# A change to a kernel

A Trainium2 kernel in Tile. Each change is traced through the code before it is run; then its result is given, and at the end why.

## The inputs

From the reference program:

~~~python
kernel_name = 'mk_gnn_resnorm_d2_gnn_r8_4030f5'
~~~

The reference program's inputs, by name, type and shape:

~~~text
x: float32 [12500, 32]
src: int32 [400000]
dst: int32 [400000]
edge_attr_16: float32 [400000, 16]
edge_attr_3: float32 [400000, 3]
L0_gnn_g1: float32 [32, 160]
L0_gnn_mu1: float32 [5, 3]
L0_gnn_sigma1: float32 [5, 3]
L0_gnn_root1: float32 [32, 32]
L0_gnn_b1: float32 [32]
L0_gnn_gam1: float32 [32]
L0_gnn_bet1: float32 [32]
L0_gnn_g2: float32 [32, 160]
L0_gnn_mu2: float32 [5, 3]
L0_gnn_sigma2: float32 [5, 3]
L0_gnn_root2: float32 [32, 32]
L0_gnn_b2: float32 [32]
L0_gnn_gam2: float32 [32]
L0_gnn_bet2: float32 [32]
L0_gnn_gs: float32 [32, 32]
L0_gnn_mus: float32 [1, 3]
L0_gnn_sigmas: float32 [1, 3]
L0_gnn_roots: float32 [32, 32]
L0_gnn_bs: float32 [32]
L0_gnn_gams: float32 [32]
L0_gnn_bets: float32 [32]
L1_gnn_Wf1: float32 [80, 64]
L1_gnn_bf1: float32 [64]
L1_gnn_Wf2: float32 [64, 64]
L1_gnn_bf2: float32 [64]
L1_gnn_Wn1: float32 [64, 64]
L1_gnn_bn1: float32 [64]
L1_gnn_Wn2: float32 [64, 32]
L1_gnn_bn2: float32 [32]
~~~

## The kernel

This version passes the check below. Parts that the changes do not touch are left out, as marked.

~~~python
from contextlib import ExitStack
import concourse.bass as bass
import concourse.tile as tile
from concourse import mybir
from concourse.bass import ds
from concourse.masks import make_identity
from concourse._compat import with_exitstack
F32 = mybir.dt.float32
F16 = mybir.dt.float16
F8 = mybir.dt.float8e4
I32 = mybir.dt.int32
AF = mybir.ActivationFunctionType
# ... lines 13 to 16 left out
P = 128
NN = 12500
NE = 400000
NT = 98
NP = NT * P
NWIN = NP + P
NCOL = NE // P
NCH = 105
# ... lines 25 to 38 left out
BT = 14
NBT = NT // BT
DONE = object()
def run(*gens):
    gens = [g for g in gens if g is not None]
    while gens:
        gens = [g for g in gens if next(g, DONE) is not DONE]
# ... lines 46 to 48 left out
def few(gen, n, after=0):
    for _ in range(after):
        yield
    for _ in range(n):
        if next(gen, DONE) is DONE:
            return
        yield
@with_exitstack
def gnn_kernel(ctx: ExitStack, tc: tile.TileContext, I, out, dbg=None):
    nc = tc.nc
    dbg = dbg or {}
    nch = dbg.get("nch", NCH)
# ... lines 61 to 67 left out
    y1d = nc.dram_tensor("y1d", (NWIN, 65), F32).ap()
# ... lines 69 to 71 left out
    d1d = nc.dram_tensor("d1d", (P, NT, 65), F32).ap()
# ... lines 73 to 75 left out
    r1d = nc.dram_tensor("r1d", (P, NT, 65), F32).ap()
    x1d = nc.dram_tensor("x1d", (NWIN, 64), F16).ap()
    ident = ctile([P, P], F32, "ident")
    make_identity(nc, ident)
    ident16 = ctile([P, P], F16, "ident16")
    nc.vector.tensor_copy(ident16, ident)
# ... lines 82 to 90 left out
    nc.vector.tensor_single_scalar(pm, iota_p[:, 0:1], NN - (NT - 1) * P + 0.5, op=ALU.is_lt)
    ones_r = ctile([1, P], F32, "ones_r")
# ... lines 93 to 101 left out
    def zero_scr(c):
        v = scr[c].rearrange("(p b a) f -> p b (a f)", p=P, b=7)
        for b in range(7):
            nc.sync.dma_start(v[:, b, :], zt)
            yield
    def zero_table(d):
        v = d.rearrange("(p a) f -> p (a f)", p=P)
        n = v.shape[1]
        k = max(j for j in range(1, zt.shape[1] + 1) if n % j == 0)
        nc.sync.dma_start(v.rearrange("p (b k) -> p b k", k=k), zt[:, None, 0:k].to_broadcast([P, n // k, k]))
    def load_kernels():
        o = 0
        for m, s in (("mu1", "sigma1"), ("mus", "sigmas"), ("mu2", "sigma2")):
            k = I[m].shape[0] * 3
            nc.sync.dma_start(mu[:, o:o + k], I[m].rearrange("k d -> (k d)").partition_broadcast(P))
            nc.sync.dma_start(sg[:, o:o + k], I[s].rearrange("k d -> (k d)").partition_broadcast(P))
# ... lines 118 to 131 left out
    def load_node_weights():
        for t, o, s in ((gam1, 0, "gam1"), (gam1, 32, "gams"), (bet1, 0, "bet1"), (bet1, 32, "bets"),
                        (gam2, 0, "gam2"), (bet2, 0, "bet2")):
            nc.sync.dma_start(t[:, o:o + 32], I[s].partition_broadcast(P))
        for q in range(4):
            nc.sync.dma_start(rw2[32 * q:32 * q + 32, q, :], I["root2"])
        nc.sync.dma_start(b2b, I["b2"].partition_broadcast(P))
        for k in range(5):
            o, e = 32 * k, 32 * k + 32
            while o < e:
                n = min(e, (o // 80 + 1) * 80) - o
                r = o - 32 * k
                nc.sync.dma_start(gt2[o % 80:o % 80 + n, o // 80, :], I["g2"][r:r + n, 32 * k:32 * k + 32])
                o += n
    def base_reg(c, eng):
        return nc.values_load(base_i[0:1, c:c + 1], engines=[eng], min_val=0, max_val=NN - 1,
                              skip_runtime_bounds_check_because="node numbers are below the number of nodes")
    def put_rows(dram, c, rows):
        nc.gpsimd.dma_start(dram[ds(base_reg(c, ET.Pool), P), :], rows, accum_op=ALU.add)
    class Conv:
# ... lines 152 to 168 left out
        def rows(self, c):
            blk = self.blks[c]
            ix = self.wp.tile([P, 2, NG], F16, tag="ix", name=f"ix{c}")
            nc.scalar.copy(ix.rearrange("p w s -> p s w"), blk[:, :, 11:13])
            yield
            pt = self.pp.tile([2 * NG, P], F16, tag="misc", name=f"pt{c}", bufs=2)
# ... lines 175 to 177 left out
            nc.scalar.copy(it, pt)
# ... lines 179 to 185 left out
        def make_hots(self, g):
# ... lines 187 to 193 left out
            nc.vector.tensor_scalar(ot[:, 2], self.dqs.pop(g), 0.0, None, op0=ALU.is_equal, saturate=False)
# ... lines 195 to 206 left out
        def store_hots(self, g):
            c, u = divmod(g, 7)
            nc.sync.dma_start(hot[c // MC][u][:, c % MC], self.hots.pop(g))
        def load_hot(self, g):
            if g < 7 * nch:
# ... lines 212 to 226 left out
        def within(self, g, k):
            return k < 7 * nch and not (self.make and g < 7 * nch - 7 <= k)
        def units(self):
            for g in range(7 * nch):
                if not self.make:
                    self.load_hot(g + HL)
                fresh = g == 0 or self.make and g == 7 * nch - 7
# ... lines 234 to 248 left out
                if g == 7 * nch - 1:
# ... lines 250 to 254 left out
        def products(self, g):
            c, u = divmod(g, 7)
            blk, nf, n = self.blks[c], self.nf, self.no
            px = self.pxs.pop(g)
# ... lines 259 to 272 left out
            nc.scalar.copy(hl[:, 0], og)
# ... lines 274 to 278 left out
        def scatter(self, g):
# ... lines 280 to 284 left out
            if self.make:
                dh, og = self.dhs.pop(g), self.ogs.pop(g)
                for t in range(7):
                    nc.tensor.matmul(ps, dh[:, t, :], og[:, t, :], start=(u == 0 and t == 0),
                                     stop=(u == 6 and t == 6))
            else:
                ot, (og, hl) = self.hots.pop(g), self.ogs.pop(g)
                for t in range(7):
                    for l in range(2):
                        nc.tensor.matmul(ps, ot[:, 2, t, :], hl[:, l, t * self.nw:(t + 1) * self.nw],
                                         start=(u == 0 and t == 0 and l == 0), stop=(u == 6 and t == 6 and l == 1))
            if u == 6:
                ss = self.wp.tile([P, self.nw], F32, tag="ss", name=f"ss{n}_{c}")
                nc.scalar.copy(ss, self.pss.pop(c))
                self.sss[c] = ss
        def tail(self, c):
            ss, gk, n = self.sss.pop(c), self.gk, self.no
            st = self.wp.tile([gk, 2, P], F32, tag="st", name=f"st{n}_{c}")
            for h in range(2):
                pst = self.pp.tile([gk, P], F32, tag="misc", name=f"pst{n}_{c}_{h}", bufs=2 if self.make else 3)
                nc.tensor.transpose(pst, ss[:, gk * h:gk * h + gk], ident)
                yield
                nc.scalar.copy(st[:, h, :], pst)
            yield
            no = self.gt.shape[2]
            nw = no + (1 if self.count else 0)
            py = self.pp.tile([P, nw], F32, tag="misc", name=f"py{n}_{c}", bufs=2 if self.make else 3)
            for h in range(2):
                nc.tensor.matmul(py[:, 0:no], st[:, h, :], self.gt[:, h, :], start=(h == 0), stop=(h == 1),
                                 skip_group_check=True)
            if self.count:
                nc.tensor.matmul(py[:, no:], ident, ss[:, 32 * self.nf:], start=False, stop=True, skip_group_check=True)
                if c > 0:
                    nc.tensor.matmul(py[0:1, :], sel[:, c - 1:c], self.last, start=False, stop=True,
                                     skip_group_check=True)
            yield
            yo = self.wp.tile([P, nw], F32, tag="yo", name=f"yo{n}_{c}", bufs=3)
            nc.scalar.copy(yo, py)
            self.last = yo
            self.yos[c] = yo
        def put(self, c):
            if self.make:
                nc.sync.dma_start(self.dram[ds(base_reg(c, ET.SP), P), :], self.yos.pop(c))
            else:
                put_rows(self.dram, c, self.yos.pop(c))
    def first_conv(qp, bp, wp, pp):
        iota_s = ctile([P, NG, JC], F16, "iota_s", qp)
        nc.gpsimd.iota(iota_s, pattern=[[1, NG], [0, JC]], base=0, channel_multiplier=0,
                       allow_small_or_imprecise_dtypes=True)
        wc = ctile([97, 6, 64], F32, "wc", qp)
        nc.gpsimd.memset(wc, 0.0)
        e16t = [ctile([97, 5, P], F32, f"e16{k}", qp) for k in range(2)]
        for e in e16t:
            nc.gpsimd.memset(e[96:97], 1.0)
        smask = ctile([P, NG, JC + 2], F16, "smask", qp)
        nc.gpsimd.memset(smask, 1.0)
        nc.gpsimd.memset(smask[:, :, 0:2], 0.0)
        ohs = [ctile([P, NG, JC + 2], F16, f"oh{k}", qp) for k in range(2)]
        for k in ohs:
            nc.gpsimd.memset(k[:, :, 0:1], 0.0)
        nc.gpsimd.memset(gt1, 0.0)
        nc.gpsimd.memset(rw2, 0.0)
        nc.gpsimd.memset(epst, 1e-5)
        ros = [ctile([P, 4, 65], F32, f"ros{k}", qp) for k in range(2)]
        for r in ros:
            nc.gpsimd.memset(r[:, :, 64:65], 0.0)
        wbd = ctile([P, 4, 64], F32, "rw1", qp)
        nc.gpsimd.memset(wbd, 0.0)
        brow = ctile([1, 4, 64], F32, "rw1b", qp)
        base_f = ctile([1, NCH], F32, "base_f", qp)
        base_m = ctile([P, NCH], F32, "base_m", qp)
        last_m = ctile([P, NCH], F32, "last_m", qp)
        xt = wp.tile([P, NT, 32], F32, tag="sb", name="xt")
        xtab = ctile([P, NT, 64], F16, "xtab", qp)
        bts, e16s, pays, poss = {}, {}, {}, {}
        cv = Conv(wp, pp, xtab, 6, 0, True, gt1, 96, 1, y1d, True, 1, 1)
        cv.ogt = [ctile([P, 7, 193], F32, f"og{k}", qp) for k in range(3)]
        for t in cv.ogt:
            nc.gpsimd.memset(t[:, :, 192:], 1.0)
        def load_wc():
            for j in range(6):
                nc.sync.dma_start(wc[16 * j:16 * j + 16, j, :], I["Wf1"][64:80, :])
# ... lines 367 to 373 stand in the diff
            for h, (w, b) in enumerate((("root1", "b1"), ("roots", "bs"))):
                o = slice(32 * h, 32 * h + 32)
                for q in range(4):
                    nc.sync.dma_start(wbd[32 * q:32 * q + 32, q, o], I[w])
                nc.sync.dma_start(brow[:, :, o],
                                  I[b].rearrange("(a b f) -> a b f", a=1, b=1).to_broadcast([1, 4, 32]))
        def roots():
# ... lines 381 to 400 stand in the diff
            si = bp.tile([P, BW], I32, tag="si", name=f"si{b}")[:, :w]
            nc.sync.dma_start(si, I["src"][:, c0:c0 + w])
            di = bp.tile([P, BW], I32, tag="di", name=f"di{b}")[:, :w]
            nc.sync.dma_start(di, I["dst"][:, c0:c0 + w])
            e3 = bp.tile([P, 3, BW], F32, tag="e3", name=f"e3{b}")[:, :, :w]
            sgi = bp.tile([P, BW], I32, tag="sgi", name=f"sgi{b}")[:, :w]
            sgf = bp.tile([P, BW], F16, tag="sgf", name=f"sgf{b}")[:, :w]
            sgm = bp.tile([P, BW], F32, tag="sgm", name=f"sgm{b}")[:, :w]
            sli = bp.tile([P, BW], I32, tag="sli", name=f"sli{b}")[:, :w]
            ds1 = bp.tile([P, BW, 2], F32, tag="ds1", name=f"ds1{b}")[:, :w, :]
            df = bp.tile([P, BW], F32, tag="df", name=f"df{b}")[:, :w]
            dl = bp.tile([P, BW], F32, tag="dl", name=f"dl{b}")[:, :w]
            q = bp.tile([P, 11, BW], F32, tag="q", name=f"q{b}")[:, :, :w]
            if not b:
                load_kernels()
                nc.sync.dma_start(e3, I["ea3"][:, :, c0:c0 + w])
            bts[b] = (sgf, sgm, ds1, dl, q)
            yield
            nc.vector.tensor_single_scalar(sgi, si, 8, op=ALU.arith_shift_right)
            nc.vector.tensor_single_scalar(sli, si, 255, op=ALU.bitwise_and)
            nc.vector.tensor_copy(sgf, sgi)
            nc.vector.tensor_scalar_add(sgm, sgf, -float(NG))
            nc.vector.tensor_scalar_add(ds1[:, :, 1], sli, 1.0)
            yield
            nc.vector.tensor_copy(df, di)
            nc.vector.tensor_tensor(
                ds1[:, :, 0].rearrange("p (c j) -> p c j", j=JC), df.rearrange("p (c j) -> p c j", j=JC),
                base_m[:, BB[b]:BB[b + 1], None].to_broadcast([P, BB[b + 1] - BB[b], JC]), op=ALU.subtract)
            nc.vector.tensor_scalar(dl, ds1[:, :, 0], 1.0, BIG, op0=ALU.is_lt, op1=ALU.mult)
            nc.vector.tensor_add(dl, dl, ds1[:, :, 0])
            nc.vector.tensor_tensor(
                df.rearrange("p (c j) -> p c j", j=JC), ds1[:, :, 0].rearrange("p (c j) -> p c j", j=JC),
                last_m[:, BB[b]:BB[b + 1], None].to_broadcast([P, BB[b + 1] - BB[b], JC]), op=ALU.is_gt)
            nc.vector.scalar_tensor_tensor(dl, df, BIG, dl, op0=ALU.mult, op1=ALU.add)
            yield
            def squares(k):
                r = []
                for d in range(3):
                    i = 3 * k + d
                    sq = wp.tile([P, BW], F32, tag="sq", name=f"sq{b}_{i}", bufs=5)[:, :w]
                    nc.scalar.activation(sq, e3[:, d, :], AF.Square, bias=nmu[:, i:i + 1])
                    r.append(sq)
                return r
            if not b:
                widths()
                kd = [P, 11, 3, JC]
                d4 = wp.tile(kd, F32, tag="pay", name="d4", bufs=3)
                nc.gpsimd.tensor_add(d4, e3[:, None, :, :].to_broadcast(kd),
                                     nmu.rearrange("p (k d) -> p k d", d=3)[:, :, :, None].to_broadcast(kd))
                nc.gpsimd.tensor_mul(d4, d4, d4)
                nc.gpsimd.tensor_mul(d4, d4, wsc.rearrange("p (k d) -> p k d", d=3)[:, :, :, None].to_broadcast(kd))
                yield
                yield
                yield
                nc.vector.tensor_reduce(q, d4.rearrange("p k d j -> p k j d"), axis=AX.X, op=ALU.add)
                return
            nc.sync.dma_start(e3, I["ea3"][:, :, c0:c0 + w])
            ahead = squares(0)
            yield
            for k in range(11):
                sqs = ahead
                if k < 10:
                    ahead = squares(k + 1)
                for d in range(3):
                    i = 3 * k + d
                    if d == 0:
                        nc.vector.tensor_scalar_mul(q[:, k, :], sqs[d], wsc[:, i:i + 1])
                    else:
                        nc.vector.scalar_tensor_tensor(q[:, k, :], sqs[d], wsc[:, i:i + 1], q[:, k, :],
                                                       op0=ALU.mult, op1=ALU.add)
                yield
        def load_e16(c):
            e16s[c] = e16t[c % 2]
            nc.sync.dma_start(e16s[c][0:96], I["ea16"][c].rearrange("q k p -> k q p"))
        def place(c):
            b, o = batch_of(c)
            sgf, sgm, ds1, dl, q = bts[b]
            nj = CB[c + 1] - CB[c]
            oh = ohs[c % 2]
            nc.vector.tensor_tensor(
                oh[:, :, 2:], sgf[:, None, o:o + JC].to_broadcast([P, NG, JC]),
                iota_s, op=ALU.is_equal)
            pa = pp.tile([P, NG], F32, tag="misc", name=f"pa{c}", bufs=2)
            for j in range(JC):
                nc.tensor.matmul(pa, tri, oh[:, :, 2 + j], start=(j == 0), stop=(j == JC - 1))
            nc.scalar.copy(oh[:, :, 1], pa)
            yield
            sc = wp.tile([P, NG, JC + 2], F16, tag="sc", name=f"sc{c}", bufs=1)
            nc.vector.tensor_tensor_scan(sc.rearrange("p s j -> p (s j)"), smask.rearrange("p s j -> p (s j)"),
                                         oh.rearrange("p s j -> p (s j)"), 0.0, op0=ALU.mult, op1=ALU.add)
            nc.vector.tensor_mul(sc, sc, oh)
            yield
            rk = pp.tile([P, JC], F32, tag="misc", name=f"rk{c}", bufs=2)
            for s in range(NG):
                nc.tensor.matmul(rk, ident16, sc[:, s, 2:], start=(s == 0), stop=(s == NG - 1))
            yield
            m = wp.tile([P, JC], F32, tag="m", name=f"m{c}")
            nc.vector.tensor_max(m[:, :nj], rk[:, :nj], dl[:, o:o + nj])
            nc.vector.tensor_max(mmax[:, :nj], mmax[:, :nj], m[:, :nj])
            nc.vector.tensor_scalar(m[:, :nj], m[:, :nj], float(P), BIG, op0=ALU.is_gt, op1=ALU.mult)
            pf = wp.tile([P, JC], F32, tag="pf", name=f"pf{c}")
            nc.vector.scalar_tensor_tensor(pf[:, :nj], rk[:, :nj], float(NG), sgm[:, o:o + nj],
                                           op0=ALU.mult, op1=ALU.add)
            pos = wp.tile([P, JC], I32, tag="pos", name=f"pos{c}", bufs=3)
            nc.vector.tensor_add(pos[:, :nj], pf[:, :nj], m[:, :nj])
            poss[c] = pos
            yield
        def payload(c):
            b, o = batch_of(c)
            sgf, sgm, ds1, dl, q = bts[b]
            e16 = e16s.pop(c)
            pay = wp.tile([P, JC, PAY], F32, tag="pay", name=f"pay{c}", bufs=3)
            pays[c] = pay
            nc.scalar.activation(pay[:, :, 64:75].rearrange("p j k -> p k j"), q[:, :, o:o + JC], AF.Exp)
            nc.scalar.copy(pay[:, :, 75:77], ds1[:, o:o + JC, :])
            pcs = {}
            for gs in ((0, 1), (2, 3), (4,)):
                for g in gs:
                    pcs[g] = pp.tile([P, 6, 64], F32, tag="pc", name=f"pc{c}_{g}", bufs=2)
                    nc.tensor.matmul(pcs[g], e16[:, g, :], wc, start=True, stop=True)
                yield
                for g in gs:
                    nc.scalar.copy(pay[:, 6 * g:6 * g + 6, 0:64], pcs[g])
            yield
        def scatter(c):
            pay, pos = pays.pop(c), poss.pop(c)
            nj = CB[c + 1] - CB[c]
            prev = []
            for j in range(nj):
                i = nc.gpsimd.indirect_dma_start(
                    out=scr[c], out_offset=bass.IndirectOffsetOnAxis(ap=pos[:, j:j + 1], axis=0),
                    in_=pay[:, j, :], in_offset=None, bounds_check=SL - 1, oob_is_err=False)
                if j == 0:
                    tc.keep_in_program_order(i)
                for r in prev:
                    tc.declare_no_dep(i.ins, r.ins, reason="positions are unique")
                prev.append(i)
        with tc.manual_schedule(engines={ET.PE, ET.DVE, ET.Activation, ET.SP}):
            nc.scalar.preload_act_table_set("natural_log_exp_and_others")
            nc.vector.memset(zt, 0.0)
            nc.vector.memset(ones_r, 1.0)
            nc.vector.memset(ones_m, 1.0)
            nc.vector.memset(mmax, 0.0)
            nc.vector.tensor_copy(ident16, ident)
            nc.vector.tensor_single_scalar(pm, iota_p[:, 0:1], NN - (NT - 1) * P + 0.5, op=ALU.is_lt)
            nc.sync.dma_start(base_i, I["dst"][0:1, :].rearrange("a (c j) -> a c j", j=JC)[:, :, 0])
            first = batch(0)
            next(first)
            load_e16(0)
            run(zero_scr(0), load_wc())
            nc.vector.tensor_copy(base_f, base_i)
            bps = pp.tile([P, NCH], F32, tag="misc", name="bps", bufs=2)
            nc.tensor.matmul(bps, ones_r, base_f, start=True, stop=True)
            nc.vector.tensor_scalar_add(base_m, bps, -1.0)
            nc.vector.memset(last_m[:, nch - 1:], BIG)
            nc.vector.tensor_sub(last_m[:, 0:nch - 1], base_m[:, 1:nch], base_m[:, 0:nch - 1])
            nc.vector.tensor_scalar_add(last_m[:, 0:nch - 1], last_m[:, 0:nch - 1], 1.0)
            nc.vector.tensor_scalar(sel, last_m, iota_p[:, 0:1], None, op0=ALU.is_equal)
# ... lines 559 to 565 stand in the diff
                a = i + 2
                if a + 1 < nch:
                    load_e16(a + 1)
# ... lines 569 to 587 stand in the diff
                    payload(a) if a < nch else None,
# ... lines 589 to 595 stand in the diff
                if 0 <= i - 3 < nch:
                    cv.put(i - 3)
                if i == 0:
                    for b in range(NBT - 1):
                        if ready(b) < nch:
                            m = wp.tile([P, 1], F32, tag="late", name=f"late{b}")
                            nc.vector.tensor_scalar(m, base_m[:, ready(b):ready(b) + 1], BT * P * (b + 1) - 1.5, BIG,
                                                    op0=ALU.is_lt, op1=ALU.mult)
                            nc.vector.tensor_max(mmax[:, 0:1], mmax[:, 0:1], m)
                if i == nch - 1:
                    unfit(wp, pp)
            for b in range(len(early), NBT):
                run(first_block(wp, pp, 2, b))
            nm1.scale(wp, gam1, bet1)
    def nodes(dram):
        return dram[0:NP, :].rearrange("(t p) f -> p t f", p=P)
    def dump(name, t):
        if name in dbg:
            nc.sync.dma_start(dbg[name].rearrange("(t p) f -> p t f", p=P), t)
    def dump_table(name, t):
        if name in dbg:
            nc.sync.dma_start(dbg[name], t[0:NP, :])
    def tiles(b):
        return slice(BT * b, BT * b + BT)
    def rsqrt(pool, a, name):
        sh = list(a.shape)
        r = pool.tile(sh, F32, tag="rsr", name=name + "r")
        nc.scalar.activation(r, a, AF.Ln)
        nc.scalar.activation(r, r, AF.Exp, scale=-0.5)
        t = pool.tile(sh, F32, tag="rst", name=name + "t")
        nc.vector.scalar_tensor_tensor(t, r, -0.5, a, op0=ALU.mult, op1=ALU.mult)
        nc.vector.tensor_mul(t, t, r)
        nc.vector.scalar_tensor_tensor(r, t, 1.5, r, op0=ALU.add, op1=ALU.mult)
        return r
    def ready(b):
        return -(-BT * P * (b + 1) * NCH // NN) + 1
    class Norm:
        def __init__(self, n, name):
            self.n, self.name = n, name
            self.piv = ctile([P, n], F32, name + "p")
            self.tot = ctile([P, 2, n], F32, name + "t")
            self.sc = ctile([P, n], F32, name + "s")
            self.of = ctile([P, n], F32, name + "o")
        def sums(self, pp, z, tag, bufs, name):
            k = 448 // self.n
            t = pp.tile([P, k, self.n], F32, tag=tag, name=self.name + name, bufs=bufs)
            for o in range(0, BT, k):
                nc.tensor.matmul(t, ones_m, z[:, o:o + k, :], start=o == 0, stop=o + k == BT)
            return t
        def total(self, wp, t, out, first):
            r = out if first else wp.tile([P, self.n], F32, tag="nr", name=self.name + "r")
            nc.vector.tensor_reduce(r, t.rearrange("p t f -> p f t"), axis=AX.X, op=ALU.add)
            if not first:
                nc.vector.tensor_add(out, out, r)
        def block(self, wp, pp, tag, bufs, b, z, sq):
            if b == 0:
                t = self.sums(pp, z, tag, bufs, "v")
                yield
                self.total(wp, t, self.piv, True)
                nc.vector.tensor_scalar_mul(self.piv, self.piv, 1.0 / (BT * P))
            nc.vector.tensor_sub(z, z, self.piv[:, None, :].to_broadcast([P, BT, self.n]))
            if b == NBT - 1:
                nc.vector.tensor_scalar_mul(z[:, BT - 1, :], z[:, BT - 1, :], pm)
            nc.scalar.activation(sq, z, AF.Square)
            yield
            ts = [self.sums(pp, v, tag, bufs, f"{b}_{q}") for q, v in enumerate((z, sq))]
            yield
            for q in range(2):
                self.total(wp, ts[q], self.tot[:, q], b == 0)
            yield
        def scale(self, wp, gam, bet):
            m, v = self.tot[:, 0], self.tot[:, 1]
            nc.vector.tensor_scalar_mul(m, m, 1.0 / NN)
            t = wp.tile([P, self.n], F32, tag="nr", name=self.name + "m")
            nc.vector.tensor_mul(t, m, m)
            nc.vector.scalar_tensor_tensor(v, v, 1.0 / NN, t, op0=ALU.mult, op1=ALU.subtract)
            nc.vector.tensor_scalar(v, v, 0.0, 1e-5, op0=ALU.max, op1=ALU.add)
            s = rsqrt(wp, v, self.name)
            nc.vector.tensor_mul(self.sc, s, gam)
            nc.vector.tensor_mul(t, m, self.sc)
            nc.vector.tensor_sub(self.of, bet, t)
    def first_block(wp, pp, bufs, b):
        t = tiles(b)
        z = wp.tile([P, BT, 65], F32, tag="nz", name=f"nz{b}", bufs=1)
        nc.sync.dma_start(z, r1d[:, t, :])
        y = wp.tile([P, BT, 65], F32, tag="ny", name=f"ny{b}", bufs=1)
        nc.sync.dma_start(y, nodes(y1d)[:, t, :])
# ... lines 683 to 690 left out
        yield from nm1.block(wp, pp, "misc", bufs, b, z[:, :, 0:64], y[:, :, 0:64])
        nc.sync.dma_start(d1d[:, t, :], z)
        yield
    def second_block(wp, pp, bufs, b, r2):
        t = tiles(b)
        y = wp.tile([P, BT, 32], F32, tag="ny", name=f"nw{b}", bufs=1)
        nc.sync.dma_start(y, nodes(y2d)[:, t, :])
# ... lines 698 to 702 left out
        yield from nm2.block(wp, pp, "misc", bufs, b, r2[:, t, :], y)
    def second_roots(wp, pp, bufs, r2):
        for g in range(25):
            nt = min(4, NT - 4 * g)
            k, t = 32 * nt, slice(4 * g, 4 * g + nt)
            tp = pp.tile([P, P], F32, tag="misc", name=f"la{g}", bufs=bufs)
            nc.tensor.transpose(tp[:k, :], r2[:, t, :].rearrange("p t f -> p (t f)"), ident)
            yield
            ts = wp.tile([P, P], F32, tag="lts", name=f"lb{g}")
            nc.scalar.copy(ts[:k, :], tp[:k, :])
            yield
            po = pp.tile([P, 4, 32], F32, tag="misc", name=f"lo{g}", bufs=bufs)
            nc.tensor.matmul(po[:, :nt, :], ts[:k, :], rw2[:k, :nt, :], start=True, stop=True)
            yield
            nc.scalar.copy(r2[:, t, :], po[:, :nt, :])
            nc.gpsimd.tensor_add(r2[:, t, :], r2[:, t, :], b2b[:, None, :].to_broadcast([P, nt, 32]))
# ... lines 719 to 726 left out
    def layer_norm(pool, z, tag, bufs, name):
        nt = z.shape[1]
        sh = [P, nt, 32]
        mean = pool.tile([P, nt], F32, tag="lmean", name=name + "m")
# ... lines 731 to 735 left out
        var = pool.tile([P, nt], F32, tag="lvar", name=name + "v")
# ... lines 737 to 740 left out
    def second_conv(wp, pp, htab):
        cv = Conv(wp, pp, htab, 5, 6, False, gt2, 80, 2, y2d, False, 1, 2)
        def first_norm():
            for b in range(NBT):
                t = tiles(b)
# ... lines 746 to 750 left out
                nc.scalar.copy(htab[:, t, 0:32], r2[:, t, :])
                nc.gpsimd.tensor_sub(htab[:, t, 32:64], r2[:, t, :], htab[:, t, 0:32])
                nc.sync.dma_start(nodes(hd1)[:, t, :], r2[:, t, :])
                yield
        def shortcut():
            for b in range(NBT):
                t = tiles(b)
# ... lines 758 to 762 left out
        with tc.manual_schedule(engines={ET.PE, ET.DVE, ET.Activation, ET.SP, ET.Pool}):
            nc.sync.dma_start(hs[:, tiles(0), :], d1d[:, tiles(0), :])
            cv.load_hot(0)
            cv.load_blk(0)
            nc.sync.dma_start(hs[:, tiles(1), :], d1d[:, tiles(1), :])
            for g in range(1, HL):
                cv.load_hot(g)
            for b in range(2, NBT):
                nc.sync.dma_start(hs[:, tiles(b), :], d1d[:, tiles(b), :])
            if nch > 1:
                cv.load_blk(1)
            fn = first_norm()
            run(few(fn, 2))
            us, lp, sp = cv.units(), second_roots(wp, pp, 3, r2), shortcut()
            early = {ready(b) + 3: b for b in range(NBT - 1) if ready(b) < nch}
            for c in range(nch + 3):
                run(few(us, 7),
                    fn if c == 0 else None,
                    cv.tail(c - 2) if 0 <= c - 2 < nch else None,
                    few(lp, max(2, 100 // max(1, nch - 1) + 1), 5) if c > 0 else None,
                    few(sp, 14 // max(1, nch - 1) + 1, 5) if c > 0 else None,
                    few(second_block(wp, pp, 3, early[c], r2), 9, 1) if c in early else None)
                if c == 0:
                    nc.sync.dma_start(x1, nodes(I["x"]))
                if c + 2 < nch:
                    cv.load_blk(c + 2)
                if 0 <= c - 3 < nch:
                    cv.put(c - 3)
            run(lp, sp)
            for b in range(len(early), NBT):
                run(second_block(wp, pp, 3, b, r2))
            nm2.scale(wp, gam2, bet2)
    def second_norm(wp, pp):
        sh = [P, BT, 32]
        for b in range(NBT):
            t = tiles(b)
# ... lines 799 to 805 left out
            nc.scalar.copy(xtab1[:, t, 0:32], x1[:, t, :])
            nc.gpsimd.tensor_sub(xtab1[:, t, 32:64], x1[:, t, :], xtab1[:, t, 0:32])
            nc.sync.dma_start(nodes(x1d)[:, t, :], xtab1[:, t, :])
        dump("x1", x1)
    def flow(wp, pp, mp2):
        nm = (nch + MC - 1) // MC
# ... lines 812 to 817 left out
        for k in range(2):
            for q in range(4):
                for h in range(2):
                    r = 32 if ((q < 2) == (k == 0)) == (h == 0) else 0
                    nc.sync.dma_start(wf[32 * q:32 * q + 32, k, h, :], I["Wf1"][r:r + 32, :])
# ... lines 823 to 855 left out
        def node_hots(g):
            dhs[g] = wp.tile([P, MC, P], F16, tag="dt", name=f"fd{g}", bufs=3)
            nc.vector.tensor_scalar(dhs[g], bcs.pop(g), iota_p[:, 0:1], None, op0=ALU.is_equal)
# ... lines 859 to 863 left out
        def rows(g):
            m, s = divmod(g, NG)
            ht, dt, win = hots[g], dhs.pop(g), wins[m]
# ... lines 867 to 882 left out
            for k in range(2):
                nc.scalar.copy(xs[:, 4 * k:7 if k else 4], xps[k][:, 0:4 - k])
            xss[g] = xs
        def pre(g):
            xs, blk = xss.pop(g), blks[g]
# ... lines 888 to 900 left out
        def split(g):
            tv, hi = tvs.pop(g), his[g % 3]
            nc.scalar.copy(hi[:, :, 0:128], tv)
# ... lines 904 to 906 left out
        def sums(g):
            m, s = divmod(g, NG)
            (hi, lo), es, ht = vals.pop(g), ess.pop(g), hots.pop(g)
# ... lines 910 to 923 left out
            blks.pop(g)
        def pack(g):
            m, s = divmod(g, NG)
            pk = wp.tile([P, 2, 65], F32, tag="pk", name=f"pk{g}")
            nc.scalar.copy(pk, pss.pop(g))
            psrs[g] = pk
            if s == NG - 1:
                hd = wp.tile([P, MC, 64], F32, tag="hd", name=f"hd{m}")
                nc.scalar.copy(hd, pds.pop(m))
                hds[m] = hd
        def keep(g):
            s = g % NG
            v = hs[:, 2 * s:2 * s + 2, :]
            if g < NG:
                nc.gpsimd.tensor_copy(v, psrs.pop(g))
            else:
                nc.gpsimd.tensor_add(v, v, psrs.pop(g))
        with tc.manual_schedule(engines={ET.PE, ET.DVE, ET.Activation, ET.SP, ET.Pool}):
            run(load_hot(0), load_blk(0), load_blk(4))
# ... lines 943 to 945 left out
            lh, lb = iter(()), [iter(()), iter(())]
            for g in range(-8, NU + 3):
                if g > -7:
# ... lines 949 to 955 left out
                    run(few(lb[0], 2), few(lb[1], 2), few(lh, 1))
# ... lines 957 to 981 left out
    def load_update_weights():
        nc.sync.dma_start(wfe[0:64, :], I["Wf2"])
        nc.sync.dma_start(wfe[64:65, :], I["bf2"].rearrange("(a f) -> a f", a=1))
        nc.sync.dma_start(wn1, I["Wn1"])
        nc.sync.dma_start(bn1, I["bn1"].rearrange("(f a) -> f a", a=1))
        nc.sync.dma_start(wn2[0:64, :], I["Wn2"])
        nc.sync.dma_start(wn2[64:65, :], I["bn2"].rearrange("(a f) -> a f", a=1))
    def node_update(wp, pp):
# ... lines 990 to 992 left out
        tp = pp.tile([64, 65], F32, tag="po", name="wt", bufs=2)
        nc.tensor.transpose(tp, wfe, ident[0:65, 0:65])
        ws = ctile([64, 65], F32, "wfet", wp)
        nc.vector.tensor_copy(ws, tp)
        pw = pp.tile([65, 64], F32, tag="po", name="ww", bufs=2)
# ... lines 998 to 1002 left out
        def size(g):
            return min(4, NT - 4 * g)
        def load(k):
            if k < GB:
                a, e = 20 * k, min(NT, 20 * k + 20)
                hbs[k] = wp.tile([P, 20, 64], F32, tag="hb", name=f"hb{k}", bufs=2)
                nc.sync.dma_start(hbs[k][:, 0:e - a, :], nodes(hdd)[:, a:e, :])
        def flip(g):
            nt = size(g)
            xp = pp.tile([65, 4, P], F32, tag="xp", name=f"xp{g}", bufs=2)
            for t in range(nt):
                nc.tensor.transpose(xp[:, t, :], hs[:, 4 * g + t, :], ident)
            xs = wp.tile([65, 4, P], F32, tag="xs", name=f"us{g}", bufs=2)
            nc.scalar.copy(xs[:, :nt, :], xp[:, :nt, :])
            xss[g] = xs
        def layer1(g):
            nt = size(g)
            f1 = pp.tile([64, 4, P], F32, tag="f1", name=f"f1{g}", bufs=2)
            nc.tensor.matmul(f1[:, :nt, :], wu, xss.pop(g)[:, :nt, :], start=True, stop=True)
            nc.scalar.activation(f2s[g % 3][0:64, :nt, :], f1[:, :nt, :], AF.Relu, bias=bn1)
        def layer2(g):
            nt = size(g)
            po = pp.tile([P, 4, 32], F32, tag="po", name=f"pno{g}", bufs=2)
            for t in range(nt):
                nc.tensor.matmul(po[:, t, :], f2s[g % 3][:, t, :], wn2, start=True, stop=True)
            v = x1[:, 4 * g:4 * g + nt, :]
            nc.vector.tensor_add(v, v, po[:, :nt, :])
        def finish(k):
            a, e = 20 * k, min(NT, 20 * k + 20)
            layer_norm(wp, x1[:, a:e, :], "lsq", 2, f"ln2_{k}")
            f = min(e, NT - 1)
            nc.sync.dma_start(out[a * P:f * P, :].rearrange("(t p) f -> p t f", p=P), x1[:, a:f, :])
            if e == NT:
                nc.sync.dma_start(out[f * P:NN, :], x1[0:NN - f * P, f, :])
        with tc.manual_schedule(engines={ET.PE, ET.DVE, ET.Activation, ET.SP, ET.Pool}):
            load(0)
            load(1)
            for g in range(27):
                if g < 25:
                    k, r = divmod(g, 5)
                    if r == 0:
                        a, e = 20 * k, min(NT, 20 * k + 20)
                        nc.gpsimd.tensor_add(hs[:, a:e, 64], hs[:, a:e, 64], cnt[:, a:e])
                        nc.vector.tensor_add(hs[:, a:e, 0:64], hs[:, a:e, 0:64], hbs.pop(k)[:, 0:e - a, :])
# ... lines 1047 to 1055 left out
    def unfit(wp, pp):
        m = wp.tile([P, 1], F32, tag="late", name="ufm")
        nc.vector.tensor_reduce(m, mmax, axis=AX.X, op=ALU.max)
        t = pp.tile([1, P], F32, tag="misc", name="uft", bufs=2)
        nc.tensor.transpose(t, m, ident)
        w = wp.tile([1, 1], F32, tag="ufw", name="ufw")
        nc.vector.tensor_reduce(w, t, axis=AX.X, op=ALU.max)
        nc.vector.tensor_single_scalar(flag, w, float(P), op=ALU.is_gt)
# ... lines 1064 to 1067 left out
    class Any:
# ... lines 1069 to 1074 left out
        def load(self, c):
            self.n = {}
            for k in ("src", "dst"):
                i = self.wp.tile([P, JC], I32, tag="gi" + k, name="gi" + k)
                nc.sync.dma_start(i, I[k].rearrange("p (c j) -> p c j", j=JC)[:, ds(c, 1), :]
# ... lines 1080 to 1097 left out
        def weights(self, c, j, k0, nk):
            e3 = self.wp.tile([P, 3], F32, tag="ge", name="ge")
            nc.sync.dma_start(e3, I["ea3"].rearrange("p d (c j) -> p c d j", j=JC)[:, ds(c, 1), :, j]
# ... lines 1101 to 1112 left out
        def add(self, table, k, j, vals, w):
            f, x, _ = self.n[k]
            tr = self.pp.tile([1, P], F32, tag="gtr", name="gtr")
            nc.tensor.transpose(tr, f[:, j:j + 1], ident)
# ... lines 1117 to 1119 left out
            nc.tensor.matmul(bc, ones_r, row, start=True, stop=True)
# ... lines 1121 to 1139 left out
    def any_conv(table, nf, k0, count, sd, yd, gt, gk):
# ... lines 1141 to 1143 left out
        with tc.tile_pool(name="g1", bufs=1) as wp, tc.tile_pool(name="gp1", bufs=1, space=PSUM) as pp:
            any_ = Any(wp, pp)
            zero_table(sd)
            with tc.For_i(0, nch, 1) as c:
                any_.load(c)
                for j in range(JC):
                    xg = any_.rows(table, "src", j, 32, F32, "gxr")
                    w = any_.weights(c, j, k0, nf)
                    og = wp.tile([P, nw], F32, tag="gog", name="gog")
                    nc.vector.tensor_tensor(
                        og[:, 0:n].rearrange("p (k f) -> p k f", f=32), xg[:, None, :].to_broadcast([P, nf, 32]),
# ... lines 1155 to 1158 left out
            with tc.For_i(0, NP, P) as r:
# ... lines 1160 to 1162 left out
                for h in range(2):
                    pst = pp.tile([gk, P], F32, tag="gps", name="gps")
                    nc.tensor.transpose(pst, ss[:, gk * h:gk * h + gk], ident)
# ... lines 1166 to 1173 left out
    def any_flow():
        with tc.tile_pool(name="g2", bufs=1) as wp, tc.tile_pool(name="gp2", bufs=1, space=PSUM) as pp:
# ... lines 1176 to 1179 left out
            for h in range(2):
                nc.sync.dma_start(wce[:, h, :], I["Wf1"][64:80, :])
                nc.sync.dma_start(wxe[32 * (1 - h):32 * (1 - h) + 32, h, :], I["Wf1"][0:32, :])
                nc.sync.dma_start(wxe[32 * h:32 * h + 32, h, :], I["Wf1"][32:64, :])
                nc.sync.dma_start(bce[:, h, :], I["bf1"].rearrange("(a f) -> a f", a=1))
            zero_table(hdd)
            zero_table(hsd)
            with tc.For_i(0, nch, 1) as c:
                any_.load(c)
                for j in range(JC):
# ... lines 1190 to 1194 left out
                    nc.tensor.transpose(xp, x, ident)
# ... lines 1196 to 1198 left out
                    nc.sync.dma_start(e, I["ea16"][ds(c, 1), j // 6, 16 * (j % 6):16 * (j % 6) + 16, :]
# ... lines 1200 to 1203 left out
                    nc.tensor.matmul(pc, ones_r, bce, start=False, stop=True)
# ... lines 1205 to 1210 left out
            nc.sync.dma_start(hs, nodes(hsd))
    cnt = ctile([P, NT], F32, "cnt")
    rc = ctile([P, NT], F32, "rc")
# ... lines 1214 to 1217 left out
    with tc.tile_pool(name="q1", bufs=1) as qp, tc.tile_pool(name="b1", bufs=2) as bp, \
            tc.tile_pool(name="w1", bufs=2) as wp, tc.tile_pool(name="ps1", bufs=1, space=PSUM) as pp:
        first_conv(qp, bp, wp, pp)
    with if_unfit():
        any_conv(I["x"], 6, 0, True, s1d, y1d, gt1, 96)
        with tc.tile_pool(name="g3", bufs=2) as wp, tc.tile_pool(name="gp3", bufs=1, space=PSUM) as pp:
            for b in range(NBT):
                run(first_block(wp, pp, 2, b))
            nm1.scale(wp, gam1, bet1)
    with tc.tile_pool(name="mid", bufs=1) as mp:
        x1 = ctile([P, NT, 32], F32, "x1", mp)
        hs = ctile([P, NT, 65], F32, "hs", mp)
        xtab1 = ctile([P, NT, 64], F16, "xtab1", mp)
# ... lines 1231 to 1234 left out
        with tc.tile_pool(name="mid2", bufs=1) as mp2:
            r2 = ctile([P, NT, 32], F32, "r2", mp2)
            with tc.tile_pool(name="ht", bufs=1) as htp:
                htab = ctile([P, NT, 64], F16, "htab", htp)
                with tc.tile_pool(name="w2", bufs=2) as wp, tc.tile_pool(name="ps2", bufs=1, space=PSUM) as pp:
                    dump_table("y1", y1d)
                    second_conv(wp, pp, htab)
                    dump_table("h", hd1)
            with if_unfit():
                any_conv(hd1, 5, 6, False, s2d, y2d, gt2, 80)
                with tc.tile_pool(name="g4", bufs=2) as wp, tc.tile_pool(name="gp4", bufs=1, space=PSUM) as pp:
                    nc.sync.dma_start(r2, nodes(hd1))
                    run(second_roots(wp, pp, 3, r2))
                    for b in range(NBT):
                        run(second_block(wp, pp, 3, b, r2))
# ... lines 1250 to 1294 left out
~~~

## The check

Each version is built for the chip and then run in the instruction-level simulator with its race detector on. The run must end, and the outputs must be finite and agree with the reference within bounds. A version can fail by a data race, a semaphore race, a deadlock, NaN or inf, wrong values, a read of memory that it has not written, or a refusal by the build. The simulator fills memory that was never written with NaN and refuses most reads of bytes that still belong to an earlier tile. Tile gives a tile its slot at its first write; tiles of one tag take their slots in the order in which the code first writes them, while other ready work may be reordered; a deadlock over slots is found when the kernel is built. The race detector takes semaphore waits and drains, with what follows from them, as order. Queue order serves between TensorE's matmuls and transposes, except in the row-tile case below; on another engine it does not order a compute instruction's write after an earlier compute instruction's read, whatever the distance. It also counts as data races, when nothing orders them, two engines on one PSUM bank and 32-partition quadrant, reads included; two matmuls from different row tiles of one tiling mode into one bank and quadrant; and two Pool instructions in which different Q7 cores both read or both write the same 16 partitions, the cores being counted from each operand's start partition. A wait on an engine's compute instruction covers its earlier compute instructions. Most reads of SBUF or PSUM bytes last written under another tensor's name are refused, padding included.

## Change 1, to the kernel above

~~~diff
--- before.py
+++ after.py
@@ -367,7 +367,9 @@
                 yield
             nc.sync.dma_start(wc[96:97], I["bf1"].rearrange("(a b f) -> a b f", a=1, b=1).to_broadcast([1, 6, 64]))
         def load_nodes():
-            nc.sync.dma_start(xt, nodes(I["x"]))
+            for b in range(NBT):
+                nc.sync.dma_start(xt[:, tiles(b), :], nodes(I["x"])[:, tiles(b), :])
+                yield
             for k in range(5):
                 nc.sync.dma_start(gt1[32 * (k % 3):32 * (k % 3) + 32, k // 3, 0:32], I["g1"][:, 32 * k:32 * k + 32])
             nc.sync.dma_start(gt1[64:96, 1, 32:64], I["gs"])
@@ -381,20 +383,26 @@
             nc.vector.tensor_copy(xtab[:, :, 0:32], xt)
             yield
             nc.vector.tensor_sub(xtab[:, :, 32:64], xt, xtab[:, :, 0:32])
-            for g in range(25):
-                nt = min(4, NT - 4 * g)
-                k = 32 * nt
-                tp = pp.tile([P, P], F32, tag="misc", name=f"rt{g}", bufs=2)
-                nc.tensor.transpose(tp[:k, :], xt[:, 4 * g:4 * g + nt, :].rearrange("p t f -> p (t f)"), ident)
-                ts = wp.tile([P, P], F32, tag="rts", name=f"rts{g}", bufs=1)
-                nc.scalar.copy(ts[:k, :], tp[:k, :])
-                yield
-                po = pp.tile([P, 4, 64], F32, tag="misc", name=f"ro{g}", bufs=2)
-                nc.tensor.matmul(po[:, :nt, :], ts[:k, :], wbd[:k, :nt, :], start=True, stop=False)
-                nc.tensor.matmul(po[:, :nt, :], ones_r, brow[:, :nt, :], start=False, stop=True)
-                rs = ros[g % 2]
-                nc.scalar.copy(rs[:, :nt, 0:64], po[:, :nt, :])
-                nc.sync.dma_start(r1d[:, 4 * g:4 * g + nt, :], rs[:, :nt, :])
+            tss = {}
+            for g in range(26):
+                if g < 25:
+                    nt = min(4, NT - 4 * g)
+                    k = 32 * nt
+                    tp = pp.tile([P, P], F32, tag="misc", name=f"rt{g}", bufs=2)
+                    nc.tensor.transpose(tp[:k, :], xt[:, 4 * g:4 * g + nt, :].rearrange("p t f -> p (t f)"), ident)
+                    tss[g] = wp.tile([P, P], F32, tag=("ny", "nz")[g % 2], name=f"rts{g}", bufs=1)
+                    nc.scalar.copy(tss[g][:k, :], tp[:k, :])
+                if g > 0:
+                    o = 4 * g - 4
+                    nt = min(4, NT - o)
+                    k = 32 * nt
+                    ts = tss.pop(g - 1)
+                    po = pp.tile([P, 4, 64], F32, tag="misc", name=f"ro{g}", bufs=2)
+                    nc.tensor.matmul(po[:, :nt, :], ts[:k, :], wbd[:k, :nt, :], start=True, stop=False)
+                    nc.tensor.matmul(po[:, :nt, :], ones_r, brow[:, :nt, :], start=False, stop=True)
+                    rs = ros[g % 2]
+                    nc.scalar.copy(rs[:, :nt, 0:64], po[:, :nt, :])
+                    nc.sync.dma_start(r1d[:, o:o + nt, :], rs[:, :nt, :])
                 yield
         def batch(b):
             c0, w = BB[b] * JC, (BB[b + 1] - BB[b]) * JC
@@ -559,7 +567,7 @@
             next(first)
             next(first)
             run(place(0), first)
-            wg = rg = iter(())
+            wg = rg = xg = iter(())
             us = cv.units()
             early = {ready(b) + 3: b for b in range(NBT - 1) if ready(b) < nch}
             for i in range(-2, nch + 3):
@@ -569,19 +577,23 @@
                 b, o = batch_of(a) if a < nch else (NB, 0)
                 if o == 0 and b + 1 < NB:
                     wg = batch(b + 1)
+                if i == -2:
+                    xg = load_nodes()
                 if i == -1:
-                    load_nodes()
-                    zero_table(y1d)
-                if i == 0:
+                    run(xg)
                     rg = roots()
                 if i == 2:
+                    zero_table(y1d)
+                if i == 4:
                     load_node_weights()
                     zero_table(y2d)
+                if i == 6:
                     zero_table(hdd)
                     nc.sync.dma_start(x1d[NP:NWIN, :].rearrange("(p a) f -> p (a f)", p=P), zt.bitcast(F16)[:, 0:64])
                 if 0 <= i < nch:
                     scatter(i)
-                run(zero_scr(a + 1) if a + 1 < nch else None,
+                run(xg if i == -2 else None,
+                    zero_scr(a + 1) if a + 1 < nch else None,
                     cv.rows(i - 1) if 0 <= i - 1 < nch - 1 else None,
                     few(us, 7 + OFF) if i == nch - 1 and i > 1 else
                     few(us, 7 - OFF, OFF) if i == 1 else few(us, 7 if i > 1 else 0),
@@ -589,7 +601,7 @@
                     place(a) if 0 < a < nch else None,
                     cv.tail(i - 3) if 0 <= i - 3 < nch else None,
                     few(wg, 20 if i == -2 else 4),
-                    few(rg, 26),
+                    few(rg, 10, 3 if i == -1 else 0),
                     few(first_block(wp, pp, 2, early[i]), 10, 1) if i in early else None,
                     few(cv.next_blk(i), 1, 5) if 0 <= i < nch - 1 else None,
                     few(cv.last_rows(i), 20, 7) if i == nch - 1 else None)
~~~

### Trace

1. Hunks in order.
- `load_nodes` becomes a generator. `xt` (tag `sb`) arrives in NBT = 7 DMAs of 14 tiles with a yield after each; the weight DMAs into `gt1`, `wbd`, `brow` follow.
- `roots` is skewed. Trip g transposes group g and multiplies group g-1. `ts` leaves tag `rts` for tags `ny`/`nz` by parity, bufs=1. PSUM tag `misc` gets two tiles in one step.
- `xg` is initialised.
- Issue points move: node loads to i=-2, `roots` to i=-1, `zero_table(y1d)` from -1 to 2, node weights and `y2d` from 2 to 4, `hdd` and the `x1d` tail from 2 to 6.
- `few(rg, 26)` becomes `few(rg, 10, 3 if i == -1 else 0)`.

2. Are all of `xt`'s bytes written before they are read? `tiles(b)` is `slice(14*b, 14*b+14)`: b=0 gives 0..13, b=3 gives 42..55, b=6 gives 84..97. NT is 98, so the cover is exact. `nodes(...)` is `p t f`, so both sides are [128, 14, 32]. `run` exhausts each generator, so the `run` at i=-2 issues all seven DMAs and, on the eighth call, the weight DMAs. `run(xg)` at i=-1 then finds a finished generator and gets `DONE` at once. `roots` is created after that, so every read of `xt`, `wbd` and `brow` follows its write in program order, and Tile tracks the dependency.

3. Do the weight DMAs now overtake the memsets? `nc.gpsimd.memset(gt1, 0.0)` and `nc.gpsimd.memset(wbd, 0.0)` stand before the manual schedule in program order, so the DMAs wait for them. `brow` is covered in both 32-column halves by h=0 and h=1. The memset of `ros` column 64 likewise precedes every store of `rs`.

4. `roots` by hand.
- g=0: nt=4, k=128, transpose to `tp`, copy to `tss[0]` in `ny`; the `g > 0` branch is skipped.
- g=1: `tss[1]` in `nz`; o=0, nt=4, `ts = tss.pop(0)`, `rs = ros[1]`, store to r1d[:, 0:4].
- g=2: the copy to `tss[2]` reuses the `ny` slot. The reader of `tss[0]` was the matmul of trip 1, already issued on PE, so the slot's release does not depend on trip 2.
- g=12: `ny` again; o=44, `nz` holds `tss[11]`.
- g=24: nt=min(4, 2)=2, k=64 in the first half; the second half recomputes nt=4, k=128 for o=92.
- g=25: only the second half; o=96, nt=2, k=64, `ts[:64]`, which is the part the copy wrote. The store covers r1d tiles 96..97.

All 98 tiles are stored, and `nt` and `k` are reset before each use. No unwritten byte of the reused slot is read.

5. Does the sharing of `ny`/`nz` with `first_block` collide? `roots` yields once after the first copy and 26 times in its loop. i=-1 takes 10 steps, i=0 ten, i=1 the remaining seven and the end, since `few` allows 10. The earliest `first_block` is at `ready(0)+3`: 14·128·105/12500 = 15.05, rounded up 16, plus 1 is 17, plus 3 is 20. So all 26 trips come before i=20 in code, and `z` and `y` are then loaded whole under their own names. Their slot is [P, 14, 65], 3640 bytes, against 512 for `ts`; the tag's size does not grow and `rts` disappears.

6. PSUM tag `misc`, bufs=2: can two tiles in one step form a cycle? PE and ACT keep program order. In one step PE does `tp`'s transpose, then `po`'s matmuls; ACT does the copy of `tp`, then that of `po`. The copy of `tp` depends on nothing in `po`, so `tp`'s slot is released before `po` needs one.

What if a neighbour holds the other slot? `place` writes `rk` in its third round, yields, and reads it on DVE a round later, with `roots` running between at i=0 and i=1. `rk` in slot A, `tp` in B; `po` needs one. Slots come from a free pool, so the B freed by `tp`'s copy serves. At i=-1 the delay of 3 puts `roots` after `rk`'s read: `place` reads it in round 3, and its position in the `run` list is before `rg`.

7. `rows(0)` at i=1 writes `pt` in its second round; whether its copy falls in that round or after a yield is left out. If it is held, `tp` takes the other slot, is copied out, and `po` takes that slot again. A strict rotation would instead make `po` wait for `pt`, whose ACT copy would stand behind `po`'s. The slots are a free pool, not a rotation, so the cycle does not arise on that account. `pa` is copied in its own round. `tail` starts at i=3 and the norm's sums at i=20, both after `roots` has ended at i=1.

8. `xtab` is filled on DVE at the first two steps of `roots`, now inside i=-1. Its consumer, `us`, starts at i=1. The order is the same, with more distance.

9. `y1d`: is it cleared before the first `put`? `cv.put(i - 3)` with c=0 is at i=3, and `zero_table(y1d)` is at i=2. Both are tracked writes to one DRAM tensor, so the later one waits for the earlier one's completion, as the Trainium skill's DMA page requires of overlapping transfers. The first read is at i=20. `y2d`, `hdd`, `x1d`, `gt2`, `rw2` and the norm weights have their printed users after the loop or in later phases; `nm1.scale` reads `gam1` after the loop. `rw2`'s memset precedes its DMAs.

10. Bank and operand rules: `tp` and `po` are separate tiles in separate banks or in a reused slot after its ACT read. `po` of [128, 4, 64] F32 is 1 KiB, within a bank. The first matmul starts the group, and the ones row at partition 0 adds to it; both row tiles begin at partition 0, in PE order. ACT reads PSUM and writes F32 to SBUF, which is legal.

11. Weighing: no data race, stale read or wrong index was found. The riskiest access is `po`'s `misc` slot while `pt` or `rk` is held; it is closed by `nc.scalar.copy(tss[g][:k, :], tp[:k, :])`, which releases `tp` before `po`. The residual risk is a slot deadlock through the unprinted lines of `rows`. The forecast is a pass.

Verdict before the run: it passes the check (chance of passing: 85 in 100).

### Result

The version passed the check.

## Why change 1 passed

A near version deadlocked:

~~~text
DeadlockException: Deadlock detected!
Tile ro10_2323 (needed by I-2324, InstMatmult from kernel.py::393) is waiting for a slot of tag 'misc' of pool 'ps1' (bufs=2); all of that tag's slots are held by pst1_0_1_2316, pt2_2252.
If the tiles on a line above must be live at the same time, raise bufs= for their tag or give some of them another tag.
  line 1291, in kernel: with tile.TileContext(nc) as tc:
~~~

From that version to this one (the hunks that bear on the fault; 2 others are left out):

~~~diff
--- before.py
+++ after.py
@@ -382,18 +384,24 @@
             yield
             nc.vector.tensor_sub(xtab[:, :, 32:64], xt, xtab[:, :, 0:32])
-            for g in range(25):
-                nt = min(4, NT - 4 * g)
-                k = 32 * nt
-                tp = pp.tile([P, P], F32, tag="misc", name=f"rt{g}", bufs=2)
-                nc.tensor.transpose(tp[:k, :], xt[:, 4 * g:4 * g + nt, :].rearrange("p t f -> p (t f)"), ident)
-                ts = wp.tile([P, P], F32, tag="rts", name=f"rts{g}", bufs=1)
-                nc.scalar.copy(ts[:k, :], tp[:k, :])
-                yield
-                po = pp.tile([P, 4, 64], F32, tag="misc", name=f"ro{g}", bufs=2)
-                nc.tensor.matmul(po[:, :nt, :], ts[:k, :], wbd[:k, :nt, :], start=True, stop=False)
-                nc.tensor.matmul(po[:, :nt, :], ones_r, brow[:, :nt, :], start=False, stop=True)
-                rs = ros[g % 2]
-                nc.scalar.copy(rs[:, :nt, 0:64], po[:, :nt, :])
-                nc.sync.dma_start(r1d[:, 4 * g:4 * g + nt, :], rs[:, :nt, :])
+            tss = {}
+            for g in range(26):
+                if g < 25:
+                    nt = min(4, NT - 4 * g)
+                    k = 32 * nt
+                    tp = pp.tile([P, P], F32, tag="misc", name=f"rt{g}", bufs=2)
+                    nc.tensor.transpose(tp[:k, :], xt[:, 4 * g:4 * g + nt, :].rearrange("p t f -> p (t f)"), ident)
+                    tss[g] = wp.tile([P, P], F32, tag=("ny", "nz")[g % 2], name=f"rts{g}", bufs=1)
+                    nc.scalar.copy(tss[g][:k, :], tp[:k, :])
+                if g > 0:
+                    o = 4 * g - 4
+                    nt = min(4, NT - o)
+                    k = 32 * nt
+                    ts = tss.pop(g - 1)
+                    po = pp.tile([P, 4, 64], F32, tag="misc", name=f"ro{g}", bufs=2)
+                    nc.tensor.matmul(po[:, :nt, :], ts[:k, :], wbd[:k, :nt, :], start=True, stop=False)
+                    nc.tensor.matmul(po[:, :nt, :], ones_r, brow[:, :nt, :], start=False, stop=True)
+                    rs = ros[g % 2]
+                    nc.scalar.copy(rs[:, :nt, 0:64], po[:, :nt, :])
+                    nc.sync.dma_start(r1d[:, o:o + nt, :], rs[:, :nt, :])
                 yield
         def batch(b):
@@ -570,17 +578,21 @@
                 if o == 0 and b + 1 < NB:
                     wg = batch(b + 1)
+                if i == -2:
+                    xg = load_nodes()
                 if i == -1:
-                    load_nodes()
-                    zero_table(y1d)
-                if i == 0:
+                    run(xg)
                     rg = roots()
                 if i == 2:
+                    zero_table(y1d)
+                if i == 4:
                     load_node_weights()
                     zero_table(y2d)
+                if i == 6:
                     zero_table(hdd)
                     nc.sync.dma_start(x1d[NP:NWIN, :].rearrange("(p a) f -> p (a f)", p=P), zt.bitcast(F16)[:, 0:64])
                 if 0 <= i < nch:
                     scatter(i)
-                run(zero_scr(a + 1) if a + 1 < nch else None,
+                run(xg if i == -2 else None,
+                    zero_scr(a + 1) if a + 1 < nch else None,
                     cv.rows(i - 1) if 0 <= i - 1 < nch - 1 else None,
                     few(us, 7 + OFF) if i == nch - 1 and i > 1 else
@@ -590,5 +602,5 @@
                     cv.tail(i - 3) if 0 <= i - 3 < nch else None,
                     few(wg, 20 if i == -2 else 4),
-                    few(rg, 7),
+                    few(rg, 10, 3 if i == -1 else 0),
                     few(first_block(wp, pp, 2, early[i]), 10, 1) if i in early else None,
                     few(cv.next_blk(i), 1, 5) if 0 <= i < nch - 1 else None,
~~~

The easiest break is two `misc` slots (bufs=2) both held across a yield when `roots` asks for one. The rule is in the message and in the code order: a tile needs a free slot at its first write, and a slot frees only after its tile's last use, here a read.

The near version has `few(rg, 7)` from i=0, with tp and po in separate steps. Group g's po is step 2g+3, so `ro10` is step 23: second round of i=3. In that round `rows(2)` has written `pt2`, and `tail(0)` has written `pst1_0_1` and yielded before `nc.scalar.copy(st[:, h, :], pst)`. Those are the message's two holders. That copy stands in code behind `nc.scalar.copy(rs[:, :nt, 0:64], po[:, :nt, :])`, so under kept program order neither can go first. That `pt2` likewise waits for a later copy is likely; its lines are left out.

The passing version starts `roots` at i=-1, does a group per step and uses `few(rg, 10, 3 if i == -1 else 0)`: steps 1–10, 11–20, 21–27, finished at i=1. `tail` first runs at i=3, so pst never meets it; one slot then suffices because tp and po are each copied in their own step. The kernel before the change was protected by `few(rg, 26)`: 51 steps from i=0 also end at i=1.

On a chip. No chip run of this version is shown, and a pass in the simulator leaves that open.

The trace in hindsight. The forecast was right. Step 7 decided it with "`tail` starts at i=3", after `roots` ends at i=1; the near run shows that this distance matters. The last step instead credits only tp's copy, which is needed but would not help with pst and pt both held.

Step 6 is false in "`place` reads it in round 3": `rk` is written in round 3 and read in round 4, as that step's own earlier words imply. The conclusion stands: with the delay of 3 the first `roots` step falls in round 4 and takes no `misc` tile; tp comes in round 5.

Step 7 rested on left-out lines of `rows`. The near message shows `pt` held across a round; the pass settles that it does no harm at i=1.

To carry over. When interleaved generators share a two-slot PSUM tag, count in which outer trip and round each takes a slot and which tiles are held over a yield there; changing a generator's step quota can move it into a trip where both slots are held.
